# A change to a kernel

A Trainium2 kernel in raw Bass. Each change is traced through the code before it is run; then its result is given, and at the end why.

## The inputs

From the reference program:

~~~python
kernel_name = 'mk_gnn_resnorm_d2_gnn_r8_336cfc'
_drawn_inputs = setup_inputs
def setup_inputs(seed: int=0):
    np.random.seed(seed)
    _w = jnp.asarray
    def _rec_inputs():
        import jax
        import jax.numpy as jnp
        _gk = jax.random.key(seed)
        x = -0.000202 + 1 * jax.random.normal(jax.random.fold_in(_gk, 1), (12500, 64), jnp.float32)
        src = jax.random.randint(jax.random.fold_in(_gk, 2), (400000,), 0, 12500, jnp.int32)
        dst = jnp.minimum((12500 * jax.random.uniform(jax.random.fold_in(_gk, 3), (400000,)) ** 2.0).astype(jnp.int32), 99999)
        _o = jnp.argsort(dst, stable=True)
        src = src[_o]
        dst = dst[_o]
        edge_attr_64 = -2.25437e-05 + 0.999858 * jax.random.normal(jax.random.fold_in(_gk, 12), (400000, 64), jnp.float32)
        edge_type_32 = jax.random.randint(jax.random.fold_in(_gk, 13), (400000,), 0, 32, jnp.int32)
        return (x, src, dst, edge_attr_64, edge_type_32)
    x, src, dst, edge_attr_64, edge_type_32 = _rec_inputs()
    def _L0_gnn_setup():
        import jax, jax.numpy as jnp
        import numpy as np
        NEG_SLOPE = 0.01
        N, E, D, R = (12500, 125000, 64, 32)
        key = jax.random.key(seed)
        ks = jax.random.split(key, 8)
        return {'nfeat': jax.random.normal(ks[0], (N, D), dtype=jnp.float32), 'efeat': jax.random.normal(ks[1], (E, D), dtype=jnp.float32), 'src': jax.random.randint(ks[2], (E,), 0, N, dtype=jnp.int32), 'dst': jax.random.randint(ks[3], (E,), 0, N, dtype=jnp.int32), 'etype': jax.random.randint(ks[4], (E,), 0, R, dtype=jnp.int32), 'relation_weight': jax.random.normal(ks[5], (R, D, D), dtype=jnp.float32) * 0.05, 'res_w1': jax.random.normal(ks[6], (D, D), dtype=jnp.float32) * 0.05, 'res_w2': jax.random.normal(ks[7], (D, D), dtype=jnp.float32) * 0.05}
    _L0_gnn_all = _L0_gnn_setup()
    _L0_gnn_in = {k: v for k, v in _L0_gnn_all.items() if k in ('relation_weight', 'res_w1', 'res_w2')}
    del _L0_gnn_all
    def _L1_gnn_setup():
        import jax, jax.numpy as jnp
        import numpy as np
        key = jax.random.key(seed)
        k1, k2, k3 = jax.random.split(key, 3)
        N_SRC, N_DST, E, D = (12500, 12500, 200000, 64)
        h = jax.random.normal(k1, (N_SRC, D), dtype=jnp.float32)
        src_idx = jax.random.randint(k2, (E,), 0, N_SRC, dtype=jnp.int32)
        dst_idx = jax.random.randint(k3, (E,), 0, N_DST, dtype=jnp.int32)
        return {'h': h, 'src_idx': src_idx, 'dst_idx': dst_idx, 'num_src': N_SRC, 'num_dst': N_DST}
    _L1_gnn_all = _L1_gnn_setup()
    _L1_gnn_in = {k: v for k, v in _L1_gnn_all.items() if k in ()}
    del _L1_gnn_all
    return {'x': x, 'src': src, 'dst': dst, 'edge_attr_64': edge_attr_64, 'edge_type_32': edge_type_32, 'L0_gnn_relation_weight': _L0_gnn_in['relation_weight'], 'L0_gnn_res_w1': _L0_gnn_in['res_w1'], 'L0_gnn_res_w2': _L0_gnn_in['res_w2']}
def setup_inputs(seed=0):
    import zlib
    import numpy as np
    out = dict(_drawn_inputs(seed))
    spreads = {}
    factors = {}
    for name, (base, spread) in spreads.items():
        noise = np.random.default_rng([zlib.crc32(name.encode()), seed]).standard_normal(out[name].shape)
        drawn = base * np.exp(spread * noise) if base else spread * noise
        out[name] = jnp.asarray(drawn.astype(out[name].dtype))
    for name, factor in factors.items():
        out[name] = (out[name] * factor).astype(out[name].dtype)
    return out
~~~

## The kernel

This version passes the check below. Parts that the changes do not touch are left out, as marked.

~~~python
import concourse.bass as bass
from concourse import mybir
from contextlib import ExitStack
F32 = mybir.dt.float32
BF16 = mybir.dt.bfloat16
I32 = mybir.dt.int32
U8 = mybir.dt.uint8
ALU = mybir.AluOpType
ACT = mybir.ActivationFunctionType
AX = mybir.AxisListType
P = 128
N, E, D, R = 12500, 400000, 64, 32
T = E // P
G = 25
CHUNKS = T // G
PAIRS = CHUNKS // 2
NB = -(-N // P)
NPAD = NB * P
TAILROWS = N - (NB - 1) * P
GB = 7
GROUPS = NB // GB
PB = 2 * GB
W = D + 1
RW = D + 2
BIG = 1.0e30
EPS = 1.0e-5
SLOPE = 0.01
PAIR_ROWS = R // 2
# ... lines 29 to 41 stand in the diff
MADE = "made by the program itself, in these bounds"
assert T * P == E and NB * P >= N and G * CHUNKS == T and GB * GROUPS == NB and GROUPS % 2 == 0
assert KEYS == P and BLOCKS * K >= STEPS and FAR % 5 == 0 and FAR % 2 == 1 and PER % 2 == 0
def later(count):
    return not (isinstance(count, int) and count == 0)
def in_rows(v, rows, n):
    flat = v if len(v.shape) == 2 else v.rearrange("p w t -> p (w t)")
    return flat[:, 0:rows * (1 + n)].rearrange("p (w t) -> p w t", t=1 + n)
class Steps:
    def __init__(self, engine, sem):
        self.engine, self.sem, self.base, self.n = engine, sem, 0, 0
    def at(self, base):
        self.base, self.n = base, 0
    def then(self, instruction):
        self.n += 1
        instruction.then_inc(self.sem, 1)
        self.engine.wait_ge(self.sem, self.base + self.n)
def node_gathers(pool, pool_past, link_sem, idx, rows, rows_in, table):
    def gather(g, s):
        pool.wait_ge(link_sem, g + 1)
        pool.sem_inc(pool_past, 1)
        for b in range(GB):
            pool.indirect_dma_start(out=rows[:, s, b, :], out_offset=None, in_=table,
                                    in_offset=bass.IndirectOffsetOnAxis(ap=idx[:, s, b:b + 1], axis=0)).then_inc(rows_in[s], 16)
    with pool.Fori(0, GROUPS // 2) as i:
        gather(2 * i, 0)
        gather(2 * i + 1, 1)
def wide_of(v, n=D):
    return v.unsqueeze(2).to_broadcast([P, v.shape[1], n])
def attention_nodes(nc, sb, ps, sem, res_w1, res_w2, x, xs, ident, iota_row, pool_past, node_end, valid, key, tail,
                    count_s, sums0, ytab):
    with ExitStack() as c:
        DEEP = 4
        landed = sb(c, "landed_n", [P, DEEP, GB, RW])
        rows = sb(c, "rows_n", [P, PB, RW])
        mask = sb(c, "mask_n", [P, GROUPS // 2, PB * P])
        shifted = sb(c, "shifted_n", [P, GROUPS // 2])
        carry = sb(c, "carry_n", [P, PB, RW])
        carry_max = sb(c, "carry_max", [P, PB])
        no_edge = sb(c, "no_edge", [P, NB])
        ex_in = sb(c, "ex_in_n", [P, 2, PB])
        most = sb(c, "most", [P, PB])
        both = sb(c, "both", [P, PB, 2, D])
        bothT = sb(c, "bothT", [P, 2, GB, P])
        part = sb(c, "part", [P, 2, PB, D])
        z = sb(c, "z", [P, PB, D])
        sq = sb(c, "sq", [P, PB, D])
        y = sb(c, "y", [P, 2, PB, D])
        eps = sb(c, "eps", [P, 1])
        spare = sb(c, "spare", [P, 2])
        rstd = sb(c, "rstd", [P, PB])
        w_raw = sb(c, "w_raw", [D, 2, D])
        wT = sb(c, "wT", [P, D])
        BANK = 512
        ps_c = ps(c, "ps_c", [P, 2, BANK])
        ps_t = [ps(c, f"ps_t{k}", [P, 4, P]) for k in range(2)]
        ps_o = [ps(c, f"ps_o{k}", [P, 2, BANK]) for k in range(2)]
        ps_w = ps_c[:, 0, 0:D]
        ex = ps_t[1][:, 3, 0:2 * PB].rearrange("p (k b) -> p k b", k=2)
        den = ps_t[1][:, 3, 2 * PB:3 * PB]
        stat = ps_o[1][:, 1, GB * D:GB * D + 4 * PB].rearrange("p (k b) -> p k b", k=4)
        def by_group(v, n):
            return v.rearrange("p (s b) d -> p s b d", s=n)
        def wide_by_group(v, n, width):
            return v.rearrange("p (s b) -> p s b", s=n).unsqueeze(3).to_broadcast([P, n, GB, width])
        def in_banks(v, n, width):
            return v[:, 0:n, 0:GB * width].rearrange("p s (b d) -> p s b d", d=width)
# ... lines 109 to 456 left out
def gnn_program(nc, x, src, dst, edge_attr, etype, rel_w, res_w1, res_w2, out):
    ctx = ExitStack()
    with ctx:
# ... lines 460 to 471 left out
        step_keys = nc.dram_tensor("step_keys", (UC * P, MT), U8).ap()
        cum_list = nc.dram_tensor("cum_list", (16 + UC * P,), I32).ap()
# ... lines 474 to 516 left out
        with ExitStack() as c1:
# ... lines 518 to 521 left out
            C0 = FAR * G
# ... lines 523 to 560 left out
            hot_high = sb(c1, "hot_high", [P, TPP, UC], BF16)
            ps_m = ps(c1, "ps_m", [P, 3, UC])
            marks = sb(c1, "marks", [P, UC])
            all_m = sb(c1, "all_m", [P, UC])
            cum = sb(c1, "cum", [P, UC])
            cum_i = sb(c1, "cum_i", [P, UC], I32)
            u_no = sb(c1, "u_no", [P, UC])
            base = sb(c1, "base", [P, UC])
            kk = sb(c1, "kk", [P, UC, MT])
            kk8 = sb(c1, "kk8", [P, UC, MT], U8)
# ... lines 571 to 595 left out
            with nc.Block() as block:
# ... lines 597 to 612 left out
                        for k in range(4):
                            sp.wait_ge(taken[k], b + 1)
                        sp.dma_start(table_by_part[:, bass.ds(b, 1), :],
                                     rows[:, s:s + 1, :, :].rearrange("p o r c -> p o (r c)")).then_inc(stored[s], 16)
                    opening(sp, store, False)
                    sp.dma_start(src_sb[:, 0:T], src_v).then_inc(idx_in, 16)
                    with nc.allow_non_contiguous_dma(reason="one number of each partition"):
                        sp.dma_start(head_next[0:P - 1, :], dst[T:E].rearrange("(p t) -> p t", p=P - 1)[:, 0:1]).then_inc(idx_in, 16)
                    sp.wait_ge(blank_ready, 1)
                    sp.dma_start(table[NPAD * PAIR_ROWS:, :].rearrange("a c -> (a c)").rearrange("(p f) -> p f", p=P),
                                 blank[:, :]).then_inc(cum_out, 16)
                    sp.dma_start(cum_list[0:16].unsqueeze(0), blank[0:1, 0:16].bitcast(I32)).then_inc(cum_out, 16)
                    part(sp, store, 1, 6)
                    sp.wait_ge(keys_ready, 1)
                    sp.dma_start(tile_keys.rearrange("(p k) e -> p (k e)", p=P), key_f[:, :]).then_inc(keys_out, 16)
                    part(sp, store, 6, 12)
                    sp.wait_ge(cum_ready, 1)
                    with nc.allow_non_contiguous_dma(reason="a list by step from one by partition"):
                        sp.dma_start(cum_list[16:].rearrange("(c p) -> p c", p=P), cum_i[:, :]).then_inc(cum_out, 16)
                    part(sp, store, 12, 14)
                    sp.wait_ge(cum_out, 48)
                    for v, at in enumerate((16, 17, 1)):
                        sp.dma_start(cum_at[:, v, :, :],
                                     cum_list[at:at + BLOCKS * K].rearrange("(p b j) -> p b j", b=LB, j=K)).then_inc(cum_in, 16)
                    part(sp, store, 14, 18)
                    sp.wait_ge(lists_ready, 1)
                    sp.dma_start(pe_list.rearrange("(p f) -> p f", p=LP), pe_rows[:, :, :].rearrange("p b j -> p (b j)")).then_inc(lists_out, 16)
                    sp.dma_start(sp_list.rearrange("(p f) -> p f", p=LP), sp_rows[:, :, :].rearrange("p b j -> p (b j)")).then_inc(lists_out, 16)
                    part(sp, store, 18, 20)
                    sp.wait_ge(lists_out, 32)
                    sp.dma_start(pe_tab[:, :], pe_list.unsqueeze(0)).then_inc(lists_in, 16)
                    sp.dma_start(sp_tab[:, :], sp_list.unsqueeze(0)).then_inc(lists_in, 16)
                    part(sp, store, 20, END)
                    closing(store)
                    sp.wait_ge(kk_ready, 1)
                    sp.dma_start(step_keys.rearrange("(c p) e -> p c e", p=P), kk8[:, :, :]).then_inc(kk_out, 16)
                    for s in range(SLOTS):
                        sp.wait_ge(stored[s], 16 * len(range(s, NB, SLOTS)))
                    sp.wait_ge(idx_in, 64)
                    sp.wait_ge(lists_in, 32)
                    sp.wait_ge(kk_out, 16)
                @block.gpsimd
                def _(pool):
                    pool.iota(iota_row[:, :], [[1, PB * P]], base=0, channel_multiplier=0,
                              allow_small_or_imprecise_dtypes=True).then_inc(iota_done, 1)
                    pool.iota(iota_col[:, :], [[0, 1]], base=0, channel_multiplier=1,
                              allow_small_or_imprecise_dtypes=True).then_inc(iota_done, 1)
                    def duplicate(b, s, i):
                        if later(b):
                            pool.wait_ge(xbT_ready, b)
                        pool.sem_inc(pool_past, 1)
                        pool.tensor_copy(xb[:, :, :], xs[:, bass.ds(b, 1), :].to_broadcast([P, 2, D])).then_inc(xb_ready, 1)
                        if later(i):
                            pool.wait_ge(stored[s], 16 * i)
                        pool.sem_inc(pool_past, 1)
                        pool.tensor_copy(rows[:, s, PAIR_ROWS - POOL_DUP:PAIR_ROWS, D:2 * D],
                                         xs[:, bass.ds(b, 1), :].to_broadcast([P, POOL_DUP, D])).then_inc(dup_ready, 1)
                    opening(pool, duplicate)
                    pool.iota(tile_no[:, :], [[1, TPP]], base=1, channel_multiplier=TPP,
                              allow_small_or_imprecise_dtypes=True).then_inc(iota_done, 1)
                    pool.iota(u_no[:, :], [[P, UC]], base=-1, channel_multiplier=1,
                              allow_small_or_imprecise_dtypes=True).then_inc(iota_done, 1)
                    pool.iota(block_no[:, :], [[K, LB]], base=0, channel_multiplier=K * LB,
                              allow_small_or_imprecise_dtypes=True).then_inc(iota_done, 1)
                    part(pool, duplicate, 1, 12)
                    pool.wait_ge(cum_ready, 1)
                    pool.wait_ge(keys_out, 16)
                    pool.sem_inc(pool_past, 1)
                    for n in range(12, 20):
                        for u in range((n - 12) * 5, min((n - 11) * 5, UC)):
                            pool.indirect_dma_start(
                                out=kk[:, u, :], out_offset=None, in_=tile_keys,
                                in_offset=bass.IndirectOffsetOnAxis(ap=cum_i[:, u:u + 1], axis=0)).then_inc(kk_in, 16)
                        part(pool, duplicate, n, n + 1)
                    part(pool, duplicate, 20, END)
                    closing(duplicate)
                    pool.wait_ge(idx_in, 64)
                    pool.sem_inc(pool_past, 1)
                    pool.indirect_dma_start(
                        out=sample[:, :], out_offset=None, in_=x,
                        in_offset=bass.IndirectOffsetOnAxis(ap=src_sb[:, 0:1], axis=0)).then_inc(sampled, 16)
                    pool.wait_ge(sampled, 16)
                @block.tensor
                def _(pe):
                    pe.wait_ge(const_done, 1)
                    def transpose_x(b, k):
                        pe.wait_ge(xb_ready, b + 1)
                        pe.sem_inc(pe_past, 1)
                        nc.tensor.transpose(ps_x[k][:, :], xb[:, :, :].rearrange("p a d -> p (a d)"), ident[:, :]).then_inc(xT_ready, 1)
                    def project(b, s, i):
                        if not (isinstance(b, int) and b == NB - 1):
                            transpose_x(b + 1, (s + 1) % 2)
                        pe.wait_ge(xbT_ready, b + 1)
                        if not later(b):
                            pe.wait_ge(w_in, 64)
                        for k in range(4):
                            if later(b):
                                pe.wait_ge(taken[k], b)
                            u, h = k // 2, k % 2
                            nc.tensor.matmul(ps_p[k][:, :], xbT[64 * h:64 * h + D, s, :],
                                             w_all[64 * h:64 * h + D, u, :, :].rearrange("d c e -> d (c e)"),
                                             start=True, stop=True).then_inc(proj_ready[k], 1)
                    transpose_x(0, 0)
                    opening(pe, project, False)
                    part(pe, project, 1, 7)
                    pe.wait_ge(hots_ready, 1)
                    for k in range(TPP):
                        last = nc.tensor.matmul(ps_m[:, 0, :], hot_low[:, k, :], hot_high[:, k, :], start=k == 0, stop=k == TPP - 1)
                    last.then_inc(marks_mm, 1)
                    part(pe, project, 7, 9)
                    pe.wait_ge(marks_ready, 1)
                    nc.tensor.matmul(ps_m[:, 1, :], upto[:, :], marks[:, :], start=True, stop=True)
                    nc.tensor.matmul(ps_m[:, 2, :], ones[:, :], marks[:, :], start=True, stop=True).then_inc(cum_mm, 1)
                    part(pe, project, 9, END)
                    closing(project)
                def take_out(engine, copy, k, b, s, i):
                    engine.wait_ge(proj_ready[k], b + 1)
                    if later(i):
                        engine.wait_ge(stored[s], 16 * i)
                    copy(rows[:, s, 4 * k:4 * k + 4, :].rearrange("p q (v e) -> p q v e", e=D)[:, :, 0:VECS:2, :],
                         ps_p[k][:, :].rearrange("p (q v e) -> p q v e", q=4, v=2)).then_inc(taken[k], 1)
                @block.vector
                def _(dve):
                    link = Steps(dve, prep)
                    nc.vector.memset(xs[96:P, LAST:, :], 0.0).then_inc(x_zero, 1)
                    nc.vector.memset(src_sb[:, T:], 0).then_inc(idx_pad, 1)
                    nc.vector.memset(dst_sb[:, 0:1], -1).then_inc(idx_pad, 1)
                    nc.vector.memset(dst_sb[:, 1 + T:], 0).then_inc(idx_pad, 1)
                    nc.vector.memset(head_next[:, :], -1).then_inc(idx_pad, 1)
                    nc.vector.memset(type_sb[:, T:], 0).then_inc(idx_pad, 1)
                    dve.wait_ge(iota_done, 2)
                    nc.vector.tensor_scalar(ident[:, :], iota_row[:, 0:P], iota_col[:, 0:1], None, ALU.is_equal).then_inc(const_done, 1)
                    def quarters(b, s, i):
                        take_out(dve, nc.vector.tensor_copy, 0, b, s, i)
                        nc.vector.tensor_copy(rows[:, s, 0:DVE_DUP, D:2 * D],
                                              xs[:, bass.ds(b, 1), :].to_broadcast([P, DVE_DUP, D]))
                        take_out(dve, nc.vector.tensor_copy, 2, b, s, i)
                    opening(dve, quarters)
                    nc.vector.memset(blank[:, :], 0.0).then_inc(blank_ready, 1)
# ... lines 752 to 773 left out
                    nc.vector.tensor_tensor(hot_high[:, :, :], iota_row[:, 0:UC].unsqueeze(1).to_broadcast([P, TPP, UC]),
                                            u_high[:, :].unsqueeze(2).to_broadcast([P, TPP, UC]), ALU.is_equal).then_inc(hots_ready, 1)
# ... lines 776 to 781 left out
                    link.then(nc.vector.tensor_tensor_scan(cum[:, :], ones[:, 0:UC], all_m[:, :], 0.0, ALU.mult, ALU.add))
# ... lines 783 to 796 left out
                    dve.wait_ge(kk_in, 16 * UC)
                    link.then(nc.vector.tensor_tensor(kk[:, :, :], kk[:, :, :], base[:, :].unsqueeze(2).to_broadcast([P, UC, MT]), ALU.subtract))
# ... lines 799 to 823 left out
        with ExitStack() as c2:
# ... lines 825 to 858 left out
            after = sb(c2, "after", [P, P])
# ... lines 860 to 863 left out
            before = sb(c2, "before", [P, NB])
# ... lines 865 to 898 left out
            with nc.Block() as block:
                @block.sync
                def _(sp):
# ... lines 902 to 924 left out
                    def far(c, s):
                        for j in range(PER):
                            inputs(PER * c + j, j % 2)
                            if j >= 2 or later(c):
                                outputs(PER * c + j - 2, j % 2)
# ... lines 930 to 939 left out
                    far(0, 0)
                    with sp.Fori(0, (FAR - 1) // 2) as i:
                        far(2 * i + 1, 1)
                        far(2 * i + 2, 0)
# ... lines 944 to 946 left out
                    def near(n, m):
                        c, s = FAR + 10 * n + m, (m + 1) % 2
                        if not isinstance(c, int) or c >= FAR + 2:
# ... lines 950 to 955 left out
                    with sp.Fori(1, (CHUNKS - FAR) // 10) as n:
# ... lines 957 to 959 left out
                def _(pool):
# ... lines 961 to 971 left out
                    with pool.Fori(0, FAR // 2) as i:
                        gather(2 * i, 0, True)
                        gather(2 * i + 1, 1, True)
                    gather(FAR - 1, 0, True)
                    gather(FAR, 1, False)
                    with pool.Fori(FAR // 2 + 1, PAIRS) as i:
# ... lines 978 to 981 left out
                def _(dve):
# ... lines 983 to 986 left out
                    nc.vector.tensor_copy(counting[:, :, :], iota_row[:, 0:LO_RUN].unsqueeze(2).to_broadcast([P, LO_RUN, 2 * G]))
                    nc.vector.tensor_scalar(off_lo[:, :], iota_row[:, 0:LO_PARTS], float(LO_RUN), None, ALU.mult)
                    link_far.then(nc.vector.tensor_scalar(off_hi[:, :], iota_row[:, 0:HI_PARTS], float(HI_RUN), None, ALU.mult))
                    link_far.then(nc.vector.tensor_scalar(lane[:, :], iota_col[:, 0:1], 1.0, None, ALU.add))
                    link_far.then(nc.vector.memset(mx[:, G:G + 1], -BIG))
                    link_far.then(nc.vector.memset(run[:, :, G], 0.0))
                    link_far.then(nc.vector.memset(keep.rearrange("p (w t) -> p w t", t=1 + G)[:, :, 0], 0.0))
                    def hots(c, link):
                        if later(c):
                            dve.wait_ge(onehot_ready, c)
                        at = bass.ds(c * G, G)
                        at_d = bass.ds(c * G + 1, G)
                        nc.vector.tensor_scalar(digit[:, 0, :, 0], src_sb[:, at], P - 1, None, ALU.bitwise_and)
                        nc.vector.tensor_scalar(digit[:, 1, :, 0], src_sb[:, at], 7, None, ALU.logical_shift_right)
                        nc.vector.tensor_scalar(digit[:, 0, :, 1], dst_sb[:, at_d], P - 1, None, ALU.bitwise_and)
                        link.then(nc.vector.tensor_scalar(digit[:, 1, :, 1], dst_sb[:, at_d], 7, None, ALU.logical_shift_right))
                        for k, rest, off, parts in ((0, rest_lo, off_lo, LO_PARTS), (1, rest_hi, off_hi, HI_PARTS)):
                            last = nc.vector.tensor_tensor(
                                rest[:, :, :], digit[:, k, :, :].rearrange("p g e -> p (g e)").unsqueeze(1).to_broadcast([P, parts, 2 * G]),
                                off[:, :].unsqueeze(2).to_broadcast([P, parts, 2 * G]), ALU.subtract)
                        link.then(last)
                        if later(c):
                            dve.wait_ge(onehot_used, c)
                        for hot, rest, run_of, parts in ((lo, rest_lo, LO_RUN, LO_PARTS), (hi, rest_hi, HI_RUN, HI_PARTS)):
                            last = nc.vector.tensor_tensor(
                                hot.rearrange("p (a b) e -> p a b e", b=run_of),
                                counting[:, 0:run_of, :].unsqueeze(1).to_broadcast([P, parts, run_of, 2 * G]),
                                rest[:, :, :].unsqueeze(2).to_broadcast([P, parts, run_of, 2 * G]),
                                ALU.is_equal)
                        last.then_inc(onehot_ready, 1)
                    hots(0, link_far)
                    assert link_far.n == SETUP
                    def picks(c, j):
                        b, k = PER * c + j, j % 2
                        dve.wait_ge(key_in[k], 16 * (PER // 2 * c + j // 2 + 1))
                        if j >= 2 or later(c):
                            dve.wait_ge(found_mm, b - 1)
                        nc.vector.tensor_scalar(pick[:, k, :], keyb[:, k, :], lane[:, 0:1], None,
                                                ALU.is_equal).then_inc(pick_ready, 1)
                    def front(c, link, far=False):
                        if far:
                            picks(c, 0)
                        if not (isinstance(c, int) and c == CHUNKS - 1):
                            hots(c + 1, link)
                        if far:
                            picks(c, 1)
                        at = bass.ds(c * G, G)
                        at_d = bass.ds(c * G + 1, G)
                        link.then(nc.vector.tensor_tensor(same[:, :], dst_sb[:, at_d], dst_sb[:, at], ALU.is_equal))
                        link.then(nc.vector.tensor_scalar(gap[:, :], same[:, :], -1.0, BIG, ALU.add, ALU.mult))
                    def back(c, s, i, link, far=False, t0=0, t1=G, before=G):
                        n, k = t1 - t0, c + (1 if t0 else 0)
                        arg_t, att_t = gd[:, s, t0:t1, :], att[:, t0:t1]
                        add_t, run_t = in_rows(add, W, n), in_rows(run, W, n)
                        dve.wait_ge(ef_in[s], 16 * (i + 1))
                        if far:
                            dve.wait_ge(gd_in[s], 16 * G * (i + 1))
                        else:
                            dve.wait_ge(pd_in[s], 16 * (i - (FAR // 2 - s)))
                        nc.vector.tensor_tensor(arg_t, arg_t, ef[:, s, t0:t1, :], ALU.add).then_inc(tanh_arg, 1)
                        if far:
                            picks(c, 2)
                        if t0:
                            dve.wait_ge(gs_rest, 16 * n)
                        else:
                            dve.wait_ge(gs_in[s], 16 * (G * i + t1))
                        dve.wait_ge(tanh_done, k + 1)
# ... lines 1054 to 1065 stand in the diff
                            nc.vector.tensor_copy(mx[:, 0:1], mx[:, G:G + 1])
                        link.then(nc.vector.tensor_copy(side[:, t0:t1], odd[:, s, t0:t1]))
                        link.then(nc.vector.tensor_tensor_scan(mx[:, 1 + t0:1 + t1], gap[:, t0:t1], att_t, mx[:, t0:t0 + 1], ALU.add, ALU.max))
                        link.then(nc.vector.tensor_tensor(ex_in[:, 0, t0:t1], att_t, mx[:, 1 + t0:1 + t1], ALU.subtract))
                        link.then(nc.vector.tensor_tensor(ex_in[:, 1, t0:t1], mx[:, t0:t1], gap[:, t0:t1], ALU.add))
                        nc.vector.tensor_tensor(ex_in[:, 1, t0:t1], ex_in[:, 1, t0:t1], mx[:, 1 + t0:1 + t1], ALU.subtract).then_inc(exp_arg, 1)
# ... lines 1072 to 1078 stand in the diff
                            add_t[:, 0:D, 1:].rearrange("p d t -> p t d"), gs[:, s, t0:t1, D:2 * D],
                            weight[:, t0:t1].unsqueeze(2).to_broadcast([P, n, D]), ALU.mult))
                        for w0, w1 in ((0, WH), (WH, W)):
                            last = nc.vector.tensor_tensor_scan(run_t[:, w0:w1, :].rearrange("p w t -> p (w t)"),
                                                                keep[:, 0:(w1 - w0) * (1 + n)],
                                                                add_t[:, w0:w1, :].rearrange("p w t -> p (w t)"),
# ... lines 1085 to 1091 stand in the diff
                        link_far.at(SETUP + c * FAR_STEPS)
                        front(c, link_far, True)
                        back(c, s, i, link_far, True)
                        assert link_far.n == FAR_STEPS, link_far.n
                    def near_chunk(c, s, i):
                        link_near.at((c - FAR) * NEAR_STEPS)
                        front(c, link_near)
                        back(c, s, i, link_near)
                        assert link_near.n == NEAR_STEPS, link_near.n
                    def counts():
                        dve.wait_ge(hist_done, 1)
                        nc.vector.tensor_copy(count_s[:, :], hist[:, 0:NB])
                        plan.then(nc.vector.tensor_copy(count_d[:, :], hist[:, NB:2 * NB]))
                        nc.vector.tensor_scalar(valid[:, :], count_d[:, :], 1.0, None, ALU.min).then_inc(counted, 1)
                        nc.vector.tensor_scalar(after[:, :], iota_row[:, 0:P], iota_col[:, 0:1], None, ALU.is_gt)
                        nc.vector.tensor_tensor(goes_on[:, :], dst_sb[:, T:T + 1], head_next[:, :], ALU.is_equal)
                        plan.then(nc.vector.tensor_scalar(small[:, 0:1], dst_sb[:, T:T + 1], 5.0, None, ALU.add))
                        plan.then(nc.vector.tensor_tensor(small[:, 1:2], small[:, 0:1], goes_on[:, :], ALU.mult))
                        plan.then(nc.vector.tensor_scalar(key[:, :], small[:, 1:2], -5.0, None, ALU.add))
                        nc.vector.tensor_copy(wide[:, 0, :], key[:, 0:1].to_broadcast([P, P]))
                        dve.wait_ge(count_mm, 1)
                        plan.then(nc.vector.tensor_copy(total[:, :], ps_all))
                        plan.then(nc.vector.tensor_tensor_scan(before[:, :], ones[:, 0:NB], total[:, :], 0.0, ALU.mult, ALU.add))
                        plan.then(nc.vector.tensor_tensor(before[:, :], before[:, :], total[:, :], ALU.subtract))
                        plan.then(nc.vector.tensor_tensor(before[:, :], before[:, :], ps_in, ALU.add))
                        nc.vector.tensor_scalar(node_end[:, :], before[:, :], -1.0, 0.0, ALU.add, ALU.max)
                        nc.vector.tensor_scalar(count_d[:, :], count_d[:, :], 1.0, None, ALU.max)
                        plan.then(nc.vector.tensor_scalar(count_s[:, :], count_s[:, :], 1.0, None, ALU.max))
                        nc.vector.reciprocal(count_d[:, :], count_d[:, :])
                        plan.then(nc.vector.reciprocal(count_s[:, :], count_s[:, :]))
                    def tails():
                        dve.wait_ge(run_ready, CHUNKS + 1)
                        nc.vector.tensor_copy(tail[:, 0:W], in_rows(run, W, G - EARLY)[:, :, G - EARLY])
                        plan.then(nc.vector.tensor_copy(tail[:, W:RW], mx[:, G:G + 1]))
                        nc.vector.tensor_copy(wide[:, 1, :], tail[:, W:RW].to_broadcast([P, P])).then_inc(tail_ready, 1)
                        dve.wait_ge(tail_mm, 1)
                        plan.then(nc.vector.tensor_scalar(group[:, :], ps_wide[:, 0, :], key[:, 0:1], None, ALU.is_equal))
                        plan.then(nc.vector.tensor_scalar(work[:, :], group[:, :], -1.0, BIG, ALU.add, ALU.mult))
                        plan.then(nc.vector.tensor_tensor(work[:, :], work[:, :], ps_wide[:, 1, :], ALU.add))
                        plan.then(nc.vector.tensor_reduce(small[:, 2:3], work[:, :], AX.X, ALU.max))
                        nc.vector.tensor_tensor(small[:, 3:4], tail[:, W:RW], small[:, 2:3], ALU.subtract).then_inc(ex_arg, 1)
                        plan.then(nc.vector.tensor_tensor(work[:, :], group[:, :], after[:, :], ALU.mult))
                        plan.then(nc.vector.tensor_reduce(small[:, 0:1], work[:, :], AX.X, ALU.max))
                        plan.then(nc.vector.tensor_scalar(small[:, 0:1], small[:, 0:1], -1.0, 1.0, ALU.mult, ALU.add))
                        plan.then(nc.vector.tensor_tensor(tail[:, W:RW], small[:, 2:3], small[:, 0:1], ALU.mult))
                        dve.wait_ge(ex_done, 1)
                        nc.vector.tensor_scalar(tail[:, 0:W], tail[:, 0:W], small[:, 1:2], None, ALU.mult)
                    far_chunk(0, 0, 0)
                    far_chunk(1, 1, 0)
                    with dve.Fori(1, FAR // 2) as i:
                        far_chunk(2 * i, 0, i)
                        far_chunk(2 * i + 1, 1, i)
                    far_chunk(FAR - 1, 0, FAR // 2)
                    near_chunk(FAR, 1, FAR // 2)
                    with dve.Fori(FAR // 2 + 1, PAIRS - 1) as i:
                        near_chunk(2 * i, 0, i)
                        near_chunk(2 * i + 1, 1, i)
                    near_chunk(CHUNKS - 3, 0, PAIRS - 1)
                    link_near.at((CHUNKS - 2 - FAR) * NEAR_STEPS)
                    front(CHUNKS - 2, link_near)
                    counts()
                    back(CHUNKS - 2, 1, PAIRS - 1, link_near)
                    front(CHUNKS - 1, link_near)
                    for t0, t1 in LAST:
                        back(CHUNKS - 1, 0, PAIRS, link_near, False, t0, t1, before=t0 or G)
                    tails()
                @block.scalar
                def _(act):
                    def take_found(b, k):
                        act.wait_ge(found_mm, b + 1)
                        if later(b) and later(b - 1):
                            act.wait_ge(found_out, 16 * (b - 1))
                        nc.scalar.copy(found[:, k, :], acc[k]).then_inc(found_ready, 1)
                    def chunk(c, s, i, far=False, t0=0, t1=G):
                        n, k = t1 - t0, c + (1 if t0 else 0)
                        arg_t, run_t, keep_t = gd[:, s, t0:t1, :], in_rows(run, W, n), in_rows(keep, WH, n)
                        if far:
                            if later(c):
                                take_found(PER * c - 1, 1)
                            take_found(PER * c, 0)
                        act.wait_ge(tanh_arg, k + 1)
                        nc.scalar.activation(arg_t, arg_t, ACT.Tanh).then_inc(tanh_done, 1)
                        if far:
                            take_found(PER * c + 1, 1)
                        act.wait_ge(exp_arg, k + 1)
                        nc.scalar.activation(weight[:, t0:t1], ex_in[:, 0, t0:t1], ACT.Exp)
                        nc.scalar.activation(decay[:, t0:t1], ex_in[:, 1, t0:t1], ACT.Exp).then_inc(decay_done, 1)
                        act.wait_ge(decay_done, k + 1)
                        if n < G:
                            nc.scalar.copy(keep_t[:, :, 0], zero[:, 0:WH])
                        nc.scalar.copy(keep_t[:, :, 1:],
# ... lines 1183 to 1188 stand in the diff
                        nc.scalar.copy(rowbuf[:, s, t0:t1, 0:W], run_t[:, :, 1:].rearrange("p w t -> p t w"))
                        nc.scalar.copy(rowbuf[:, s, t0:t1, W], mx[:, 1 + t0:1 + t1]).then_inc(rows_ready, 1)
# ... lines 1191 to 1198 stand in the diff
                        chunk(2 * i, 0, i, True)
                        chunk(2 * i + 1, 1, i, True)
                    chunk(FAR - 1, 0, FAR // 2, True)
                    take_found(BLOCKS - 1, 1)
                    chunk(FAR, 1, FAR // 2)
                    with act.Fori(FAR // 2 + 1, PAIRS) as i:
                        chunk(2 * i, 0, i)
                        chunk(2 * i + 1, 1, i)
                    for t0, t1 in LAST:
                        chunk(CHUNKS - 1, 0, PAIRS, False, t0, t1)
                    act.wait_ge(ex_arg, 1)
                    nc.scalar.activation(small[:, 1:2], small[:, 3:4], ACT.Exp).then_inc(ex_done, 1)
                    act.wait_ge(stored[0], 16 * (PAIRS + 2))
                    act.wait_ge(stored[1], 16 * PAIRS)
                @block.tensor
                def _(pe):
                    pe.wait_ge(init_done, 1)
                    nc.tensor.matmul(hist, zero[:, 0:P], zero[:, 0:2 * NB], start=True, stop=False)
                    def histogram(c):
                        pe.wait_ge(onehot_ready, c + 1)
                        for g in range(G):
                            for e in range(2):
                                last = nc.tensor.matmul(hist[:, e * NB:(e + 1) * NB], lo[:, :, 2 * g + e], hi[:, :, 2 * g + e],
                                                        start=False, stop=False)
                        last.then_inc(onehot_used, 1)
                    def walk(c, j):
                        b, k = PER * c + j, j % 2
                        _, slots = nc.values_load_multi_w_load_instructions(
                            pe_tab[0:1, bass.ds(16 * b, 16)], engines=[mybir.EngineType.PE], min_val=0, max_val=K,
                            skip_runtime_bounds_check_because=MADE)
                        if j >= 2 or later(c):
                            pe.wait_ge(found_ready, b - 1)
                        for h in range(2):
                            nc.tensor.matmul(acc[k][:, h * BANK:(h + 1) * BANK], zero[:, 0:P], zero[:, :], start=True, stop=False)
                        pe.wait_ge(win_in[k], 32 * (PER // 2 * c + j // 2 + 1))
                        pe.wait_ge(pick_ready, b + 1)
                        for t in range(K):
                            at_w = nc.s_assert_within(slots[0] - slots[t] + t, 0, K - 1, skip_runtime_bounds_check_because=MADE) if t else 0
                            nc.tensor.matmul(acc[k][0:MT, bass.ds(slots[t] * D, D)], pick[:, k, t * MT:(t + 1) * MT],
                                             win[:, k, bass.ds(at_w, 1), :].rearrange("p o d -> p (o d)"), start=False, stop=False)
                        nc.tensor.matmul(acc[k][:, BANK:BANK + D], zero[:, 0:P], zero[:, 0:D], start=False, stop=True)
                        if j or later(c):
                            pe.wait_ge(found_ready, b)
                        nc.tensor.matmul(acc[k][:, 0:D], ident[:, :], found[:, 1 - k, bass.ds(slots[K] * D, D)],
                                         start=False, stop=True).then_inc(found_mm, 1)
                    histogram(0)
                    for j in range(PER):
                        walk(0, j)
                    with pe.Fori(1, FAR) as c:
                        histogram(c)
                        for j in range(PER):
                            walk(c, j)
                    with pe.Fori(FAR, CHUNKS) as c:
                        histogram(c)
                    nc.tensor.matmul(hist, zero[:, 0:P], zero[:, 0:2 * NB], start=False, stop=True).then_inc(hist_done, 1)
                    pe.wait_ge(counted, 1)
                    nc.tensor.matmul(ps_in, upto[:, :], count_d[:, :], start=True, stop=True)
                    nc.tensor.matmul(ps_all, ones[:, :], count_d[:, :], start=True, stop=True).then_inc(count_mm, 1)
                    pe.wait_ge(tail_ready, 1)
                    nc.tensor.matmul(ps_wide[:, 0, :], wide[:, 0, :], ident[:, :], start=True, stop=True)
                    nc.tensor.matmul(ps_wide[:, 1, :], wide[:, 1, :], ident[:, :], start=True, stop=True).then_inc(tail_mm, 1)
        xs = sb(ctx, "xs", [P, NB, D])
        attention_nodes(nc, sb, ps, sem, res_w1, res_w2, x, xs, ident, iota_row, pool_past, node_end, valid, key, tail,
                        count_s, sums0, ytab)
        with ExitStack() as c4:
            idx = sb(c4, "idx", [P, 2, G], I32)
            gy = sb(c4, "gy", [P, 2, G, D])
# ... lines 1266 to 1380 left out
~~~

## The check

Each version is built for the chip and then run in the instruction-level simulator with its race detector on. The run must end, and the outputs must be finite and agree with the reference within bounds. A version can fail by a data race, a semaphore race, a deadlock, NaN or inf, wrong values, a read of memory that it has not written, or a refusal by the build. The simulator fills memory that was never written with NaN and refuses most reads of bytes that still belong to an earlier tile.

## Change 1, to the kernel above

~~~diff
--- before.py
+++ after.py
@@ -29,13 +29,13 @@
 VECS = 3
 KEYS = 4 * R
 MT = 5 * G
-FAR = 55
+FAR = 45
 TPP = (CHUNKS - FAR) // 5
 TILES = P * TPP
 WINDOWS = NPAD // 4
 STEPS = TILES - 1 + N // 4
 K = 15
-PER = 6
+PER = 8
 BLOCKS = PER * FAR
 UC = -(-(BLOCKS * K + 1) // P)
 SPARE_W = K
@@ -1054,12 +1054,14 @@
                         vec = gs[:, s, t0:t1, :].rearrange("p g (c d) -> p g c d", c=2)
                         nc.vector.tensor_tensor(prod[:, t0:t1, :], arg_t, vec[:, :, 0, :], ALU.mult)
                         link.then(nc.vector.tensor_tensor(arg_t, arg_t, vec[:, :, 1, :], ALU.mult))
+                        if far:
+                            picks(c, 3)
                         if later(k):
                             dve.wait_ge(rows_ready, k)
                         nc.vector.tensor_reduce(att_of[:, 0, t0:t1], prod[:, t0:t1, :], AX.X, ALU.add)
                         link.then(nc.vector.tensor_reduce(att_of[:, 1, t0:t1], arg_t, AX.X, ALU.add))
                         if far:
-                            picks(c, 3)
+                            picks(c, 4)
                         nc.vector.tensor_copy(add_t[:, :, 0], in_rows(run, W, before)[:, :, before])
                         link.then(nc.vector.copy_predicated(att_t, odd[:, s, t0:t1], att_of[:, 1, t0:t1]))
                         if not t0:
@@ -1072,7 +1074,7 @@
                         link.then(nc.vector.copy_predicated(gs[:, s, t0:t1, D:2 * D],
                                                             side[:, t0:t1].unsqueeze(2).to_broadcast([P, n, D]), gs[:, s, t0:t1, 0:D]))
                         if far:
-                            picks(c, 4)
+                            picks(c, 5)
                         dve.wait_ge(keep_ready, k + 1)
                         nc.vector.tensor_copy(add_t[:, D, 1:], weight[:, t0:t1])
                         link.then(nc.vector.tensor_tensor(
@@ -1085,7 +1087,8 @@
                                                                 0.0, ALU.mult, ALU.add)
                         last.then_inc(run_ready, 1)
                         if far:
-                            picks(c, 5)
+                            picks(c, 6)
+                            picks(c, 7)
                         if not (isinstance(c, int) and c == CHUNKS - 1):
                             edge_rows(link, c + 2, s, far)
                     def far_chunk(c, s, i):
@@ -1183,6 +1186,7 @@
                                        decay[:, t0:t1].unsqueeze(1).to_broadcast([P, WH, n])).then_inc(keep_ready, 1)
                         if far:
                             take_found(PER * c + 2, 0)
+                            take_found(PER * c + 3, 1)
                         act.wait_ge(run_ready, k + 1)
                         if later(i):
                             act.wait_ge(stored[s], 16 * i)
@@ -1191,8 +1195,9 @@
                         act.wait_ge(rows_ready, k + 1)
                         act.dma_start(sums0_v[:, bass.ds(c * G + t0, n), :], rowbuf[:, s, t0:t1, :]).then_inc(stored[s], 16)
                         if far:
-                            take_found(PER * c + 3, 1)
                             take_found(PER * c + 4, 0)
+                            take_found(PER * c + 5, 1)
+                            take_found(PER * c + 6, 0)
                     chunk(0, 0, 0, True)
                     chunk(1, 1, 0, True)
                     with act.Fori(1, FAR // 2) as i:
~~~

### Trace

1. The diff, hunk by hunk.
 - Constants: `FAR` 55 to 45 and `PER` 6 to 8, which feed `TPP`, `TILES`, `STEPS`, `BLOCKS` and `UC`.
 - `back`: a new `picks(c, 3)` before the `rows_ready` wait, and the later one becomes `picks(c, 4)` (`pick`, `keyb`, `key_in`, `found_mm`, `pick_ready`).
 - `back`: 4 becomes 5 before `keep_ready`; 5 becomes 6 and 7 after `run_ready`.
 - Scalar `chunk`: `take_found` +3 added before the `run_ready` wait; +4, +5, +6 after the store (`found`, `acc`, `found_ready`, `found_out`).

2. Derived numbers. `TPP` = (125-45)//5 = 16 (was 14). `TILES` = 2048. `STEPS` = 2047 + 3125 = 5172 (was 4916). `BLOCKS` = 8*45 = 360 (was 330). `BLOCKS*K` = 5400, at least 5172. The asserts hold: 45 % 5 == 0, 45 is odd, 8 is even, and `KEYS` = 128. `UC` = ceil(5401/128) = 43, where it was ceil(4951/128) = 39.

3. Loops over `FAR`. Far chunks run 0, 1, then `Fori(1, 22)` covers 2 to 43, then 44 with slot 0. `near_chunk(FAR, 1, 22)` handles 45, and `Fori(23, ...)` resumes at 46. On sync, `Fori(1, 8)` has n = 1 to 7 in tens over 80 near chunks. The parities agree with the old ones.

4. Does the new order of picks and takes in the second phase form a cycle? `picks` for block b waits `found_mm >= b-1`, and `walk` for b waits `found_ready >= b`.
 - With c = 1, `picks(1, 3)` is block 11 and needs `found_mm` 10, so block 9 must be finished. That needs the take of block 8, which the scalar engine does before its tanh.
 - `picks(1, 4)` needs block 10, hence the take of 9, done after tanh.
 - `picks(1, 5)` needs block 11, hence the take of 10. It follows `keep_ready`, whose inputs were released by `exp_arg` before this pick.
 - `picks(1, 6)` needs the take of 11, which precedes the scalar engine's `run_ready` wait.
 - `picks(1, 7)` needs the take of 12. That is after `run_ready`, which the vector engine has already incremented.
 The takes run 7, 8, 9, 10, 11, 12, 13, 14 with alternating k, and the final `take_found(359, 1)` closes the list. No cycle appears in the printed waits.

5. Who else uses `UC` in the first phase? Tables `kk`, `kk8`, `cum_i`, `ps_m`, `marks` and `hot_high` are declared from it. `ps_m` is 3*43*4 = 516 bytes per partition, within a 2 KiB bank. `kk` grows by 4*125*4 = 2000 bytes and `kk8` by 500; the total cannot be formed because other allocations are left out. `LB` and `LP` are also in unprinted lines.

6. The Pool gathers that fill `kk` are written as
 `for n in range(12, 20):`
 `for u in range((n - 12) * 5, min((n - 11) * 5, UC)):`
 Does this still reach every column? n = 12 gives u = 0 to 4. n = 15 gives 15 to 19. n = 19, the last, gives `range(35, min(40, 43))`, which is 35 to 39. That is 8 * 5 = 40 gathers. With `UC` = 39 the `min` cut the last trip to 35 to 38, so all 39 were issued. With 43, columns 40, 41 and 42 have no gather; afterwards Pool goes on to `part(pool, duplicate, 20, END)`.

7. The consumer is on the vector engine: `dve.wait_ge(kk_in, 16 * UC)`, so 16*43 = 688. Each gather adds 16 by `.then_inc(kk_in, 16)`, which gives 40*16 = 640. With 16 written in each `.then_inc`, no gather can supply more. The whole Pool stream of this block is printed and has no other increment of `kk_in`; every other printed user of it is this wait. The counter stops 48 short.

8. What follows from the stall: vector never reaches the subtraction on `kk`. Sync waits `kk_ready` before storing `step_keys`, and the block cannot end. The unfilled columns of `kk` are not read, because the wait stands in front of the only printed reader, so a read of unwritten bytes does not come first.

9. Ranking. The shortage on `kk_in` holds on every schedule and lies in the first phase, before any of the moved picks or takes run. A space refusal from some kilobytes of growth is only possible and has no printed support. The forecast is a hang at the vector engine's wait for 688.

Verdict before the run: it deadlocks (chance of passing: 3 in 100).

### Result

The version deadlocked.

~~~text
DeadlockException: Deadlock detected!
simulate(): machine quiescent with 23 timeline(s) still parked — deadlock:
  The program has branches, so an instruction said to be still to come may never run.
  Core 0: DVE is stuck at I-1745 (TensorTensor, kernel.py:798): kk_in (Sem139) is 640 and must be >= 688. Everything found on this core that adds to it has run; PL I-902 (DMACopy, kernel.py:683) is the last in program order.
  Core 0: SP is stuck at I-404 (EventSemaphore, just before kernel.py:615): taken0 (Sem117) is 92 and must be >= 93. DVE I-1755 (TensorCopy, kernel.py:732) would add 1, but comes 5 instructions after I-1745, where DVE is stuck; 5 more instructions would add to it.
  Core 0: PL is stuck at I-1000 (EventSemaphore, just before kernel.py:664): xbT_ready (Sem112) is 95 and must be >= 96. ACT I-1862 (TensorCopy, kernel.py:812) adds 1 on each
~~~

## Trying a fix

Steps 6 and 7 found it: `kk_in` is 640 and must be at least 688, three gathers short for `UC` = 43. DVE stops there; `taken0` and the cut `xbT_ready` line follow likely from that. The Pool loop needs six columns a trip, keeping the count of waits.

~~~diff
--- before.py
+++ after.py
@@ -680,5 +680,5 @@
                     pool.sem_inc(pool_past, 1)
                     for n in range(12, 20):
-                        for u in range((n - 12) * 5, min((n - 11) * 5, UC)):
+                        for u in range((n - 12) * 6, min((n - 11) * 6, UC)):
                             pool.indirect_dma_start(
                                 out=kk[:, u, :], out_offset=None, in_=tile_keys,
~~~

Seven trips of six issue columns 0 to 41 and the last issues column 42, so 43 gathers bring `kk_in` to 688 and fill all of `kk`. They are still issued within the same eight trips, before `part(pool, duplicate, 20, END)`, so no new wait arises. What remains is the second phase, hidden until now: the moved picks and takes show no cycle in the printed lines, but sync's waits there are partly left out. A pass is likely. Chance of passing: 84 in 100.

The patched version passed the check.

The run confirms that all columns are gathered and that the second phase with the moved picks and takes ends with right values; those hunks were not tested alone, and the patched version was not run on a chip. The patch cures the fault. It adds no wait and keeps the whole change. The literal 6 still caps the loop at 48 columns; a step taken from `UC`, such as `-(-UC // 8)`, would follow later changes.

## Why change 1 failed

The rule comes from the code: the increments that the streams can issue together must reach the threshold of the wait on them. The loop's reach is fixed by its trips and its literal step, while the threshold grows with `UC`. Before the change the loop could reach 40 columns, one more than `UC` = 39 needed. A chip would hang as well (not run), since the hang page of the Trainium skill names unsatisfiable semaphore waits as a cause.

The trace in hindsight. Step 6 decided it, by running the Pool loop to its last trip, and step 7 compared the total with the wait. Both hold. Step 4 is borne out by the patched version, which keeps the moved picks and takes. Step 5 left the space total open because allocations are left out; the deadlock came in the simulator, so the build accepted the sizes. Step 8 names the sync engine's wait for `kk_ready`; in the run sync stopped before it, at `taken0`, whose missing increment stands behind the stuck vector instruction.

To carry over. When a change to constants raises a derived count such as `UC`, recount every loop that splits that count over a fixed number of trips with a literal step, and compare its total increments with the wait that uses the count.
